# A change to a kernel

A Trainium2 kernel in raw Bass. Each change is traced through the code before it is run; then its result is given, and at the end why.

## The inputs

From the reference program:

~~~python
kernel_name = 'mk_conv_preact_d4_conv_nchw256_r4_36ddb8'
~~~

The reference program's inputs, by name, type and shape:

~~~text
x: float32 [32, 64, 56, 56]
L0_conv_W1: float32 [64, 64, 3, 3]
L0_conv_b1: float32 [64]
L0_conv_g1: float32 [64]
L0_conv_bb1: float32 [64]
L0_conv_W2: float32 [64, 64, 3, 3]
L0_conv_b2: float32 [64]
L0_conv_g2: float32 [64]
L0_conv_bb2: float32 [64]
L1_conv_bn1_g: float32 [64]
L1_conv_bn1_b: float32 [64]
L1_conv_bn1_m: float32 [64]
L1_conv_bn1_v: float32 [64]
L1_conv_conv1_w: float32 [64, 64, 3, 3]
L1_conv_bn2_g: float32 [64]
L1_conv_bn2_b: float32 [64]
L1_conv_bn2_m: float32 [64]
L1_conv_bn2_v: float32 [64]
L1_conv_conv2_w: float32 [64, 64, 3, 3]
L1_conv_threshold: float32 [1]
L2_conv_w1: float32 [32, 32, 3, 3]
L2_conv_w2: float32 [32, 32, 3, 3]
L2_conv_g1: float32 [32]
L2_conv_b1: float32 [32]
L2_conv_g2: float32 [64]
L2_conv_b2: float32 [64]
L2_conv_g3: float32 [32]
L2_conv_b3: float32 [32]
L3_conv_offset_w: float32 [18, 64, 3, 3]
L3_conv_deform_w: float32 [64, 64, 3, 3]
~~~

## The kernel

This version passes the check below. Parts that the changes do not touch are left out, as marked.

~~~python
from contextlib import ExitStack
import numpy as np
import concourse.bass as bass
from concourse import mybir
F32 = mybir.dt.float32
BF16 = mybir.dt.bfloat16
U32 = mybir.dt.uint32
ALU = mybir.AluOpType
ACT = mybir.ActivationFunctionType
AX_X = mybir.AxisListType.X
B, C, H, W = 32, 64, 56, 56
P = 128
HW = H * W
PAIRS = B // 2
ROWS = 8
CH = ROWS * W
NCH = H // ROWS
PW = W + 2
PADDED = (H + 2) * PW
TAPS = 9
# ... lines 21 to 28 left out
TY, TX = H + 2, W + 3
ENTRY = 2 * C
IMAGE_ENTRIES = TY * TX
TABLE_IMAGES = 4
PX_TILES = 2 * HW // P
SLOTS = 7
# ... lines 35 to 40 left out
def need(eng, sem, value):
    if not (isinstance(value, int) and value <= 0):
        eng.wait_ge(sem, value)
# ... lines 44 to 49 left out
        self.eng, self.sem, self.base, self.n, self.steps = eng, sem, turn * steps, 0, steps
# ... lines 51 to 56 left out
SC = 196
RC = 2 * SC
NR = HW // RC
# ... lines 60 to 64 left out
SCH = CH // 2
NS = HW // SCH
SUMS = 2 * NS
PART_ROWS = 64 + SUMS
# ... lines 69 to 90 left out
        mm = pe.matmul(ps[32 * q:32 * q + 32, bank, at:at + SC], select[:, k, :], source[:, c * SC:(c + 1) * SC],
                       start=(k == 0), stop=(k == ROUNDS - 1))
# ... lines 93 to 95 left out
        mm = pe.matmul(ps[:, bank, h * SC:(h + 1) * SC], ones[:, 2 * d + h, :], parts[:, :], start=True, stop=True)
# ... lines 97 to 105 left out
def chunk(j):
    return slice(j * CH, (j + 1) * CH)
def channel_sums(pe, out, select, source):
    for j in range(NS):
        mm = pe.matmul(out, select[:, j, :], source[:, j * SCH:(j + 1) * SCH], start=(j == 0), stop=(j == NS - 1))
# ... lines 111 to 113 left out
        mm = pe.matmul(out[:, h * SCH:(h + 1) * SCH], ones[:, 2 * j + h, :], parts[:, :], start=True, stop=True)
    return mm
def inner(pad):
    return pad.rearrange("p (y x) -> p y x", x=PW)[:, 1:H + 1, 1:W + 1]
def inner_rows(pad, j):
    return pad.rearrange("p (y x) -> p y x", x=PW)[:, 1 + ROWS * j:1 + ROWS * (j + 1), 1:W + 1]
def window(pad, j, tap):
    dy, dx = divmod(tap, 3)
    return pad.rearrange("p (y x) -> p y x", x=PW)[:, ROWS * j + dy:ROWS * (j + 1) + dy, dx:dx + W]
# ... lines 123 to 127 left out
def rows_of(ap):
    return ap.rearrange("p (y x) -> p y x", x=W)
class Kept:
    pass
class Scope:
    def __init__(self, nc, stack, prefix):
        self.nc, self.stack, self.prefix, self.sems = nc, stack, prefix, []
# ... lines 135 to 138 left out
    def sb(self, name, shape, dtype=F32):
        return self.stack.enter_context(self.nc.sbuf_tensor(self.prefix + name, shape, dtype))
    def ps(self, name, shape, dtype=F32):
        return self.stack.enter_context(self.nc.psum_tensor(self.prefix + name, shape, dtype))
    def sem(self, name):
        self.sems.append(self.nc.alloc_semaphore(self.prefix + name))
        return self.sems[-1]
# ... lines 146 to 156 left out
        spread = s.sb("spread", [PART_ROWS, NS * P])
        quad_ones = s.sb("quad_ones", [P, SLICES * P])
        max_one = s.sb("max_one", [1, 1])
        ps = s.ps("ps", [P, 8, 512])
# ... lines 161 to 278 left out
def l0_conv_phase(nc, k, first):
    weights = k.w01 if first else k.w02
# ... lines 281 to 283 left out
    with ExitStack() as stack:
# ... lines 285 to 295 left out
        parts_a, parts_b, high, middle = (s.sb(n, [P, SC], BF16) for n in ("parts_a", "parts_b", "high", "middle"))
        st = s.sb("st", [P, 6 * NCH])
        vstat = s.sb("vstat", [P, 6 * NR * PAIRS])
        mv = s.sb("mv", [P, 2])
        gm = s.sb("gm", [P, 8])
        zeros = s.sb("zeros", [TY, TX * ENTRY // 4]) if first else None
        ps = s.ps("ps", [P, 8, 512])
        CONV, SUM_A, SUM_B, SPREAD = (0, 1, 2, 3), 4, 5, (6, 7)
# ... lines 304 to 311 left out
        conv_done, u_ready, sums_b, fb_v, fb_a, factor_b, spread_b, out_ready, stats, stored = (
            s.sem(n) for n in ("conv_done", "u_ready", "sums_b", "fb_v", "fb_a", "factor_b", "spread_b",
                               "out_ready", "stats", "stored"))
        end_v, end_a, end_pe, last_factor = (s.sem(n) for n in ("end_v", "end_a", "end_pe", "last_factor"))
        blank, filled, passed = (s.sem(n) for n in ("blank", "filled", "passed"))
# ... lines 317 to 377 left out
                def normalise(n):
                    if first:
                        act.wait_ge(g_ready, 2 * n + 2)
                    else:
                        act.wait_ge(x_in, 16 * n + 16)
                    need(act, v_written, n * NR)
                    act.activation(tile[:, :], xt[:, :], ACT.Identity if first else ACT.Relu,
                                   bias=shift, scale=scale).then_inc(tile_ready, 1)
                    need(act, sums_a, n)
                    act.activation(square[:, :], xt[:, :], ACT.Square, bias=shift, scale=scale).then_inc(sq_ready, 1)
# ... lines 388 to 674 left out
def mixed_phase(nc, k):
    with ExitStack() as stack:
# ... lines 677 to 685 left out
        middle = s.sb("middle", [SUMS, SCH], BF16)
# ... lines 687 to 694 left out
        ps = s.ps("ps", [P, 8, 512])
        CONV, SUM, SPREAD, SMALL = (0, 1), (2, 3, 7), (4, 5), 6
        CONV2 = CONV + SUM + CONV
        N = NCH
# ... lines 699 to 725 left out
        with nc.Block() as block:
# ... lines 727 to 865 left out
            def _(pe):
# ... lines 867 to 923 left out
                def b_conv2(i, chunks):
                    w = k.q2[:, :].rearrange("p (t o) -> p t o", t=TAPS)
                    for j in chunks:
# ... lines 927 to 933 left out
                        for tap in range(TAPS):
                            mm = pe.matmul(ps[:, CONV2[j], 0:CH], w[:, tap, :], window(a2pad[:, :], j, tap),
# ... lines 936 to 942 left out
                def c_conv(i, chunks):
                    parts = [w[:, :].rearrange("p (t o) -> p t o", t=TAPS) for w in k.s1]
                    pe.wait_ge(signed, i + 1)
                    for j in chunks:
# ... lines 947 to 950 left out
                        for n in range(3 * TAPS):
                            mm = pe.matmul(ps[:, CONV[j % 2], 0:CH], parts[n % 3][:, n // 3, :],
# ... lines 953 to 966 left out
            def _(dve):
# ... lines 968 to 977 left out
                def a_start(i):
                    need(dve, sqx, i)
                    src = k.gn0[:, 2 * i:2 * i + 2] if isinstance(i, int) else k.gn0[:, bass.ds(i * 2, 2)]
# ... lines 981 to 1047 left out
                def a_x1(i):
# ... lines 1049 to 1052 left out
                    for j in range(N):
                        dve.wait_ge(x1_ready, i * N + (j + 1))
                        ins = dve.bn_stats(st1[:, 6 * j:6 * j + 6], x1t[:, chunk(j)])
# ... lines 1056 to 1100 left out
                def moments(i, j):
                    at = i * (6 * N) + 6 * j
# ... lines 1103 to 1162 left out
def sign_conv_phase(nc, k):
    with ExitStack() as stack:
# ... lines 1165 to 1171 left out
        gm = s.sb("gm", [P, 8])
        ps = s.ps("ps", [P, 8, 512])
        N, SMALL = NCH, 6
        x2_in, l_in, z_ready, x3_stored = ([s.sem(f"{n}{b}") for b in range(2)]
# ... lines 1176 to 1179 left out
        end_v, end_a, end_pe = s.sem("end_v"), s.sem("end_a"), s.sem("end_pe")
        def turns(eng, step):
# ... lines 1182 to 1184 left out
        def pipeline(eng, order):
            def step(m, b, ahead):
# ... lines 1187 to 1195 left out
        with nc.Block() as block:
            @block.sync
            def _(sp):
                def loads(m, b):
                    row = sp.snap(m * (2 * P) + b * P)
                    sp.wait_ge(x3_ready, m * 2 - (2 - b) + 1)
                    sp.dma_start(x2t[b][:, :], k.x2[bass.ds(row, P), :]).then_inc(x2_in[b], 16)
                    sp.dma_start(lt[b][:, :], k.l1[bass.ds(row, P), :]).then_inc(l_in[b], 16)
# ... lines 1204 to 1211 left out
            def _(pool):
                for pad in spad:
                    pool.memset(pad[:, :], 0.0).then_inc(bordered, 1)
                def store(m, b):
                    pool.wait_ge(x3_ready, m * 2 + (b + 1))
                    for img in range(2):
                        for g in range(2):
                            for h in range(2):
                                at = img * C + 32 * g + 16 * h
                                dst = k.x3s[bass.ds(m * 4 + (2 * b + img), 1), :, 2 * g + h, :].rearrange(
                                    "a i n -> (a i) n")
                                pool.dma_start(dst, x3[b][at:at + 16, :]).then_inc(x3_stored[b], 16)
                    pool.wait_ge(l2_ready, m * (2 * N) + (b + 1) * N)
                    for img in range(2):
                        for odd in range(2):
                            dst = k.l2[bass.ds(m * 4 + (2 * b + img), 1), odd, :, :].rearrange("a c n -> (a c) n")
                            at = 64 * odd + 32 * img
                            pool.dma_start(dst, l2[at:at + 32, :]).then_inc(l2_stored, 16)
                turns(pool, store)
                for b in range(2):
                    pool.wait_ge(x3_stored[b], 8 * 16 * PAIRS // 2)
            @block.scalar
            def _(act):
                act.wait_ge(bordered, 2)
                def affine(m, b):
# ... lines 1237 to 1239 left out
                    act.activation(zt[b][:, :], x2t[b][:, :], ACT.Identity, bias=co[:, 2 * b + 1:2 * b + 2],
                                   scale=co[:, 2 * b:2 * b + 1]).then_inc(z_ready[b], 1)
                def sign(m, b):
                    act.wait_ge(x3_ready, m * 2 + (b + 1))
                    need(act, conv, m * (2 * N) + (b - 1) * N)
                    act.activation(inner(spad[b][:, :]), rows_of(x3[b][:, :]), ACT.Sign).then_inc(signed, 1)
                def evacuate(chunks):
                    def part(m, b):
                        for j in chunks:
# ... lines 1249 to 1251 left out
                            act.activation(uc[:, n % 2, :], ps[:, n % 2, 0:SCH], ACT.Copy).then_inc(uc_ready, 1)
# ... lines 1253 to 1256 left out
                act.activation(gm[:, 5:6], gm[:, 4:5], ACT.Sqrt, bias=k.eps[:, :]).then_inc(end_a, 1)
            @block.tensor
            def _(pe):
                parts = [w[:, :].rearrange("p (t o) -> p t o", t=PAIR_TAPS) for w in k.s2]
                def step(m, b):
                    pe.wait_ge(signed, m * 2 + (b + 1))
                    for j in range(N):
                        n = b * N + j
                        need(pe, uc_ready, m * (2 * N) + (0 if n < 2 else n - 1))
                        for t in range(3 * PAIR_TAPS):
                            mm = pe.matmul(ps[:, n % 2, 0:SCH], parts[t % 3][:, t // 3, :],
                                           every_other_row(spad[b][:, :], j, t // 3),
                                           start=(t == 0), stop=(t == 3 * PAIR_TAPS - 1))
                        mm.then_inc(conv, 1)
                turns(pe, step)
                pe.wait_ge(end_v, 2)
                pe.matmul(ps[:, SMALL, 0:3], k.p4[:, :], st[:, 0:3], start=True, stop=True).then_inc(end_pe, 1)
            @block.vector
            def _(dve):
# ... lines 1276 to 1283 left out
                def normalise(m, b):
                    dve.wait_ge(z_ready[b], m + 1)
                    dve.wait_ge(l_in[b], m * 16 + 16)
                    need(dve, x3_stored[b], m * (8 * 16))
                    need(dve, signed, m * 2)
                    dve.scalar_tensor_tensor(x3[b][:, :], lt[b][:, :], k.bn3[:, 1:2], zt[b][:, :],
                                             ALU.mult, ALU.add).then_inc(x3_ready, 1)
# ... lines 1291 to 1320 left out
                c.then(dve.tensor_tensor(k.bn4[:, 0:1], k.prm[:, 19:20], gm[:, 6:7], ALU.mult))
                c.then(dve.tensor_tensor(gm[:, 7:8], gm[:, 0:1], k.bn4[:, 0:1], ALU.mult))
                c.then(dve.tensor_tensor(k.bn4[:, 1:2], k.prm[:, 20:21], gm[:, 7:8], ALU.subtract))
                c.end()
def deform_phase(nc, io, k):
# ... lines 1326 to 1339 stand in the diff
        s = Scope(nc, stack, "e_")
        g = s.sb("g", [P, SLOTS, TAPS * CORNERS])
# ... lines 1342 to 1363 stand in the diff
                               "st_s", "mm_s", "gn_s", "sd_s", "pad_ready"))
# ... lines 1365 to 1372 stand in the diff
        x3_back, stored = s.sem("x3_back"), s.sem("stored")
# ... lines 1374 to 1379 stand in the diff
                for dst, name in ((base, "c_base"), (index_base, "c_index"), (w_off, "w3_off"), (w_def, "w3_def")):
                    sp.dma_start(dst[:, :], io[name]).then_inc(const_in, 16)
                def prepare(n):
                    row = n * P if isinstance(n, int) else sp.snap(n * P)
                    img = n * 2 if isinstance(n, int) else sp.snap(n * 2)
                    if not isinstance(n, int):
                        pause(sp, step, n * STEPS, passed)
                        pause(sp, x3_stored, n * 16, passed)
                        pause(sp, pad_ready, n, passed)
                        pause(sp, x3_used, n - 1, passed)
                    sp.dma_start(x3t[:, :], k.x2[bass.ds(row, P), :]).then_inc(x2_in, 16)
                    for b in range(2):
                        sp.dma_start(tmp[b * C:b * C + 32, :].rearrange("c (q n) -> c q n", q=2),
                                     k.l2[bass.ds(img + b, 1), :, :, :].rearrange("a q c n -> (a c) q n")
                                     ).then_inc(l4_in, 16)
                    row = n * P if isinstance(n, int) else sp.snap(n * P)
                    sp.wait_ge(x3_step, n * 5 + 4)
                    sp.dma_start(tmp[:, :], k.x3s_rows[bass.ds(row, P), :]).then_inc(s_in, 16)
# ... lines 1398 to 1407 stand in the diff
                    row = p * P if isinstance(p, int) else sp.snap(p * P)
                    pause(sp, step, PAIRS * STEPS if last else p * STEPS + 2 * STEPS, passed)
                    pause(sp, x3_stored, 16 * PAIRS if last else p * 16 + 32, passed)
                    pause(sp, pad_ready, PAIRS if last else p + 2, passed)
                    if last:
                        sp.wait_ge(x3_used, p)
                    sp.dma_start(x3t[:, :], k.x3[bass.ds(row, P), :]).then_inc(x3_back, 16)
                    row = p * P if isinstance(p, int) else sp.snap(p * P)
                    sp.wait_ge(x3_used, p + 1)
                    sp.dma_start(io["out"][bass.ds(row, P), :], big[:, :]).then_inc(stored, 16)
# ... lines 1418 to 1424 left out
            def _(pool):
                pool.memset(pad[:, :], 0.0).then_inc(cleared, 1)
                pool.memset(rt[:, :], 0.0).then_inc(cleared, 1)
                table = k.table.rearrange("b y x c -> (b y x c)").rearrange("(n c) -> n c", c=CORNERS)
                def gather(slot):
                    for tap in range(TAPS):
                        pool.indirect_dma_start(
                            out=g[:, slot, tap * CORNERS:(tap + 1) * CORNERS], out_offset=None, in_=table,
                            in_offset=bass.IndirectOffsetOnAxis(ap=index_slots[:, slot, tap:tap + 1], axis=1),
                        ).then_inc(gathered[slot], 16)
                for slot in range(SLOTS):
                    pool.wait_ge(index_ready, slot + 1)
# ... lines 1437 to 1508 stand in the diff
                pair(PAIRS - 1, PAIRS - 2, None)
                finish(PAIRS - 1)
# ... lines 1511 to 1546 stand in the diff
                            if lo < hi:
                                rows = slice(32 * b, 32 * b + 2 * TAPS)
                                to = b * HW + lo - t * P
                                mm = pe.matmul(ps[to:to + hi - lo, PREP[half], col * 2 * TAPS:(col + 1) * 2 * TAPS],
# ... lines 1551 to 1591 stand in the diff
                pair(PAIRS - 1, None)
            @block.vector
            def _(dve):
                by_tap = lambda buffer, width: buffer.rearrange("p (n w) -> p n w", w=width)
                dve.memset(table_half[:, :], 0.0).then_inc(half_ready, 1)
# ... lines 1597 to 1613 left out
                def statistics(n):
                    dve.wait_ge(x3_step, n * 5 + 5)
                    for j in range(N):
                        ins = dve.bn_stats(st[:, 6 * j:6 * j + 6], x3t[:, chunk(j)])
                    ins.then_inc(st_s, 1)
                    pause(dve, st_s, n * 2 + 1, passed)
                    dve.bn_aggr(mv[:, :], st[:, :]).then_inc(st_s, 1)
                def moments(n):
                    c = Chain(dve, gn_s, n, 4)
                    dve.wait_ge(mm_s, n + 1)
                    c.then(dve.tensor_copy(gm[:, 0:3], ps[:, SMALL, 0:3]))
                    c.then(dve.scalar_tensor_tensor(gm[:, 4:5], gm[:, 2:3], gm[:, 2:3], gm[:, 1:2], ALU.mult, ALU.add))
                def scale(n):
                    c = Chain(dve, gn_s, n, 4)
                    c.n = 2
                    dve.wait_ge(sd_s, n + 1)
                    c.then(dve.reciprocal(gm[:, 6:7], gm[:, 5:6]))
                    dve.scalar_tensor_tensor(gm[:, 7:8], gm[:, 0:1], -1.0, gm[:, 6:7], ALU.mult,
                                             ALU.mult).then_inc(gn_s, 1)
                def positions(n, part):
# ... lines 1634 to 1636 left out
                    w4 = by_tap(w_next[:, :], 4)
                    if part == 0:
                        for half, (lo, hi) in enumerate(((0, 25), (25, PX_TILES))):
                            cols = slice(lo * 2 * TAPS, hi * 2 * TAPS)
                            dve.wait_ge(off_turned, n * 2 + (half + 1))
# ... lines 1642 to 1664 left out
                def hand_over(n):
# ... lines 1666 to 1670 left out
                    else:
                        dve.tensor_copy(index_now[:, K3:K3 + GK], index_next[:, 0:GK]).then_inc(switched, 1)
                        pause(dve, switched, n * 3, passed)
                def between(n, at_tile):
                    if at_tile == X3_AT:
                        x3_parts(n)
                    elif at_tile == X3_SUM_AT:
                        x3_sum(n)
                    elif at_tile == STATS_AT:
                        statistics(n)
                    elif at_tile == MOMENTS_AT:
                        moments(n)
                    elif at_tile == SCALE_AT:
                        scale(n)
                    elif POSITIONS_AT <= at_tile < POSITIONS_AT + STEPS // 2:
# ... lines 1686 to 1691 stand in the diff
                        dve.wait_ge(out_ready, p * len(BLOCKS) + len(BLOCKS))
                        for j in range(N):
                            ins = dve.bn_stats(sty[:, 6 * j:6 * j + 6], big[:, chunk(j)])
                        ins.then_inc(final_v, 1)
                        pause(dve, final_v, p * 3 + 1, passed)
                        c.n = 1
                        c.then(dve.bn_aggr(fin[:, 0:2], sty[:, :]))
                    elif part == 1:
                        dve.wait_ge(final_a, p * 2 + 1)
                        c.n = 2
                        c.then(dve.tensor_tensor(fin[:, 3:4], fin[:, 0:1], fin[:, 2:3], ALU.add))
                    else:
                        dve.wait_ge(final_a, p * 2 + 2)
# ... lines 1705 to 1751 stand in the diff
                        if behind is not None and FINISH_AT <= at_tile < FINISH_AT + 3:
                            finish(behind, at_tile - FINISH_AT)
                        if ahead is not None:
                            between(ahead, at_tile)
# ... lines 1756 to 1778 left out
        k.pg, k.pd, k.ident = (s.sb(n, [P, P]) for n in ("pg", "pd", "ident"))
        k.eps, k.bn4 = s.sb("eps", [P, 1]), s.sb("bn4", [P, 2])
# ... lines 1781 to 1806 left out
def layouts(inputs):
# ... lines 1808 to 1820 left out
    def taps_first(w):
        return np.ascontiguousarray(w.reshape(w.shape[0], w.shape[1], TAPS).transpose(1, 2, 0))
# ... lines 1823 to 1828 left out
    rows = a["L1_conv_conv1_w"].reshape(C, TAPS * C)
# ... lines 1830 to 1837 left out
            for i in range(32):
                full[inputs_at[32 * (o // 16) + i], :, outputs_at[o]] = t[i, :, o]
        out[f"w2{n}"] = twice(full) if n == 1 else both_rows(full)
    off = np.zeros((2, C, TAPS, C), np.float32)
# ... lines 1842 to 1850 stand in the diff
        if name == "L1_conv_threshold":
            prm[:, :, n] = v[0]
        elif name in ("L2_conv_g1", "L2_conv_b1"):
            prm[:, place[:32], n] = v
        elif name in ("L2_conv_g2", "L2_conv_b2"):
            prm[:, place, n] = v
        elif name in ("L2_conv_g3", "L2_conv_b3"):
# ... lines 1858 to 1862 left out
    img, c = p // C, p % C
# ... lines 1864 to 1867 left out
    spread = np.zeros((PART_ROWS, NS * P), np.float32)
# ... lines 1869 to 1874 left out
    for n in range(ROUNDS):
        for m in range(3):
            quad_sel[p, n, 8 * m + 2 * n + img] = 1.0
        for q in range(QUADS):
            for h in range(2):
                rows = (quad == q) & (part < 3) & (row == 2 * n + h)
# ... lines 1881 to 1885 left out
    group = same & (c[:, None] // 2 == c[None, :] // 2)
# ... lines 1887 to 1893 left out
    for at in range(0, P, 32):
# ... lines 1895 to 1900 left out
    tap = np.arange(TAPS)[None, None, :]
# ... lines 1902 to 1920 left out
~~~

## The check

Each version is built for the chip and then run in the instruction-level simulator with its race detector on. The run must end, and the outputs must be finite and agree with the reference within bounds. A version can fail by a data race, a semaphore race, a deadlock, NaN or inf, wrong values, a read of memory that it has not written, or a refusal by the build. The simulator fills memory that was never written with NaN and refuses most reads of bytes that still belong to an earlier tile.

## Change 1, to the kernel above

~~~diff
--- before.py
+++ after.py
@@ -1326,14 +1326,13 @@
     K3 = PX_TILES * TAPS
     GK = SLOTS * TAPS
     N = NCH
-    BATCHES = tuple((lo, lo + 3) for lo in range(0, TAPS, 3))
-    BOUNDS = (0, 7, 13, 19, 25, 31, 37, 43, PX_TILES)
-    BLOCKS = tuple(zip(BOUNDS, BOUNDS[1:]))
-    LONGEST, MIDDLE = 7, PX_TILES // 2
-    QUARTER = P // 4
-    ROW_TURNS = H // ROWS
-    FINISH_AT, X3_AT, X3_SUM_AT, STATS_AT, MOMENTS_AT, SCALE_AT, POSITIONS_AT = 4, 8, 10, 11, 13, 15, 34
-    MEANS_BLOCK, ROWS_BLOCK, OFFSETS_BLOCK, TURN_BLOCK = 1, 2, 3, 4
+    MIDDLE = PX_TILES // 2
+    BLOCKS = tuple((t, t + 4) for t in range(0, MIDDLE, 4)) + ((MIDDLE, MIDDLE + 1),) + tuple(
+        (t, t + 4) for t in range(MIDDLE + 1, PX_TILES, 4))
+    DUOS = TAPS // 2
+    FINISH_AT, X3_AT, X3_SUM_AT, STATS_AT, MEANS_AT, MOMENTS_AT, ROOT_AT, SCALE_AT, PAD_AT = 2, 6, 8, 9, 9, 11, 12, 13, 14
+    ROWS_AT, OFFSETS_AT, TURN_AT, POSITIONS_AT = 15, 23, 31, 36
+    ROW_TURNS, TURN_TILES = H // 4, 13
     OFF_ROWS = 32 + 2 * TAPS
     STEPS = 16
     with ExitStack() as stack:
@@ -1342,22 +1341,24 @@
         index_slots = s.sb("index_slots", [P, SLOTS, TAPS], U32)
         index_next, index_now = s.sb("index_next", [P, K3], U32), s.sb("index_now", [P, K3 + GK], U32)
         w_next, w_now = s.sb("w_next", [P, K3 * 4]), s.sb("w_now", [P, K3 * 4])
-        turned = s.sb("turned", [P, 2, TAPS * 2, LONGEST * QUARTER])
+        sums = s.sb("sums", [P, SLOTS, TAPS * C])
+        corners = s.sb("corners", [P, 2, (DUOS + 1) * 4 * P])
         x3t, tmp = s.sb("x3t", [P, HW]), s.sb("tmp", [P, HW])
         pad = s.sb("pad", [P, PADDED])
         big = s.sb("big", [P, HW])
-        rt = s.sb("rt", [P, (H + 3) * C])
+        rt = s.sb("rt", [W, 2 * (H + 3) * C])
         base, index_base = s.sb("base", [P, 2 * K3]), s.sb("index_base", [P, K3])
         table_half = s.sb("table_half", [P, 1])
-        w_off, w_def = s.sb("w_off", [P, TAPS * C]), s.sb("w_def", [P, TAPS * 2 * P])
+        w_off, w_def = s.sb("w_off", [P, TAPS * C]), s.sb("w_def", [P, (DUOS + 1) * C])
         st, mv, gm = s.sb("st", [P, 6 * N]), s.sb("mv", [P, 2]), s.sb("gm", [P, 8])
         sty, fin = s.sb("sty", [P, 6 * N]), s.sb("fin", [P, 8])
         coord, floor_, frac = (tmp[:, n * 2 * K3:(n + 1) * 2 * K3] for n in range(3))
         flat = tmp[:, 6 * K3:7 * K3]
         ps = s.ps("ps", [P, 8, 512])
-        OUT, PREP, HALF, WEIGHTS = (0, 1, 2, 3), (4, 5), 6, 7
+        TURN, ODD_OUT, PREP = (0, 1), 2, (3, 4)
         SMALL = PREP[1]
-        RING = PREP + OUT
+        vector_ps = ps[:, 5:8, :].rearrange("p b n -> p (b n)")
+        half, weights = vector_ps[:, 0:TAPS * 2 * C], vector_ps[:, TAPS * 2 * C:TAPS * 2 * C + GK * 4]
         padv = pad[:, :].rearrange("p (y x) -> p y x", x=PW)
         (const_in, cleared, x2_in, l4_in, s_in, x3_step, x3_stored, st_s, mm_s, gn_s, sd_s, pad_ready) = (
             s.sem(n) for n in ("const_in", "cleared", "x2_in", "l4_in", "s_in", "x3_step", "x3_stored",
@@ -1365,8 +1366,9 @@
         (rows_turned, rt_ready, off_conv, off_ready, off_turned, step, index_ready) = (
             s.sem(n) for n in ("rows_turned", "rt_ready", "off_conv", "off_ready", "off_turned",
                                "coord_step", "index_ready"))
-        (weighted, joined, added, summed, passed, out_done, out_ready) = (
-            s.sem(n) for n in ("weighted", "joined", "added", "summed", "passed", "out_done", "out_ready"))
+        (weighted, joined, added, passed, turned, duos_ready, odd_ready, out_done, out_ready) = (
+            s.sem(n) for n in ("weighted", "joined", "added", "passed", "turned", "duos_ready", "odd_ready",
+                               "out_done", "out_ready"))
         (final_v, final_a, x3_used, switched, table_stored, w_loaded) = (
             s.sem(n) for n in ("final_v", "final_a", "x3_used", "switched", "table_stored", "w_loaded"))
         half_ready = s.sem("half_ready")
@@ -1374,6 +1376,12 @@
         gathered = [s.sem(f"gathered{n}") for n in range(SLOTS)]
         def at(buffer, start, width):
             return buffer[:, start:start + width] if isinstance(start, int) else buffer[:, bass.ds(start, width)]
+        def block_of(at_tile):
+            return max(n for n, (lo, hi) in enumerate(BLOCKS) if lo <= at_tile)
+        def odd_half(n):
+            return slice(C, P) if BLOCKS[n][0] <= MIDDLE else slice(0, C)
+        def odd_column(at_tile):
+            return P if at_tile == MIDDLE else (at_tile - BLOCKS[block_of(at_tile)][0]) * P
         with nc.Block() as block:
             @block.sync
             def _(sp):
@@ -1398,10 +1406,10 @@
                     sp.wait_ge(x3_step, n * 5 + 5)
                     sp.dma_start(k.x3[bass.ds(row, P), :], x3t[:, :]).then_inc(x3_stored, 16)
                     img = n * 2 % TABLE_IMAGES if isinstance(n, int) else sp.snap((n % 2) * 2)
-                    sp.wait_ge(rt_ready, n * ROW_TURNS + ROW_TURNS)
+                    sp.wait_ge(rt_ready, n * (H // 4) + H // 4)
                     for b in range(2):
-                        src = bass.AP(tensor=rt, offset=b * C * (H + 3) * C,
-                                      ap=[[(H + 3) * C, W], [C, TY], [1, ENTRY]])
+                        src = bass.AP(tensor=rt, offset=b * (H + 3) * C,
+                                      ap=[[2 * (H + 3) * C, W], [C, TY], [1, ENTRY]])
                         dst = k.table[bass.ds(img + b, 1), :, 1:W + 1, :].rearrange("a y x c -> x (a y) c")
                         sp.dma_start(dst, src).then_inc(table_stored, 16)
                 def finish(p, last=False):
@@ -1437,72 +1445,86 @@
                     gather(slot)
                 with pool.Fori(1, PAIRS * GROUPS) as r:
                     for slot in range(SLOTS):
-                        pool.wait_ge(summed, (r - 1) * SLOTS + (slot + 1))
+                        pool.wait_ge(added, (r - 1) * SLOTS + (slot + 1))
                         pause(pool, index_ready, r * SLOTS + (slot + 1), passed)
                         gather(slot)
             @block.scalar
             def _(act):
-                def root(n):
-                    act.wait_ge(gn_s, n * 4 + 2)
-                    act.activation(gm[:, 5:6], gm[:, 4:5], ACT.Sqrt, bias=k.eps[:, :]).then_inc(sd_s, 1)
-                def normalise(n):
-                    act.wait_ge(gn_s, n * 4 + 4)
-                    act.wait_ge(cleared, 2)
-                    need(act, off_conv, n * N)
-                    act.activation(inner(pad[:, :]), rows_of(x3t[:, :]), ACT.Identity, bias=gm[:, 7:8],
-                                   scale=gm[:, 6:7]).then_inc(pad_ready, 1)
-                def columns(n):
+                def columns(n, turns):
                     need(act, table_stored, n * 32)
-                    for q in range(ROW_TURNS):
+                    by_row = rt[:, :].rearrange("p (i y c) -> p y i c", i=2, c=C)
+                    for q in turns:
                         act.wait_ge(rows_turned, n * ROW_TURNS + (q + 1))
-                        act.activation(rt[:, (1 + ROWS * q) * C:(1 + ROWS * q + ROWS) * C],
-                                       ps[:, RING[q % len(RING)], :], ACT.Copy).then_inc(rt_ready, 1)
-                def offsets(n):
-                    act.wait_ge(x3_stored, n * 16 + 16)
-                    for j in range(N):
+                        act.activation(by_row[:, 1 + 4 * q:5 + 4 * q, :, :],
+                                       ps[0:W, PREP[q % 2], :].rearrange("p (y i c) -> p y i c", y=4, i=2),
+                                       ACT.Copy).then_inc(rt_ready, 1)
+                def between(n, at_tile):
+                    if at_tile == ROOT_AT:
+                        act.wait_ge(gn_s, n * 4 + 2)
+                        act.activation(gm[:, 5:6], gm[:, 4:5], ACT.Sqrt, bias=k.eps[:, :]).then_inc(sd_s, 1)
+                    elif at_tile == PAD_AT:
+                        act.wait_ge(gn_s, n * 4 + 4)
+                        act.wait_ge(cleared, 2)
+                        need(act, off_conv, n * N)
+                        act.activation(inner(pad[:, :]), rows_of(x3t[:, :]), ACT.Identity, bias=gm[:, 7:8],
+                                       scale=gm[:, 6:7]).then_inc(pad_ready, 1)
+                    elif ROWS_AT < at_tile <= ROWS_AT + ROW_TURNS // 2:
+                        q = 2 * (at_tile - ROWS_AT - 1)
+                        columns(n, (q, q + 1))
+                    elif OFFSETS_AT < at_tile <= OFFSETS_AT + N:
+                        j = at_tile - OFFSETS_AT - 1
+                        if j == 0:
+                            act.wait_ge(x3_stored, n * 16 + 16)
                         act.wait_ge(off_conv, n * N + (j + 1))
-                        act.activation(x3t[0:OFF_ROWS, chunk(j)], ps[0:OFF_ROWS, RING[j % len(RING)], 0:CH],
+                        act.activation(x3t[0:OFF_ROWS, chunk(j)], ps[0:OFF_ROWS, PREP[j % 2], 0:CH],
                                        ACT.Copy).then_inc(off_ready, 1)
+                def tile(p, at_tile):
+                    n = block_of(at_tile)
+                    lo, hi = BLOCKS[n]
+                    wide = (hi - lo) * P
+                    copy = corners[:, n % 2, :]
+                    act.wait_ge(turned, p * PX_TILES + (at_tile + 1))
+                    if at_tile == lo:
+                        need(act, out_done, p * len(BLOCKS) + (n if n == 0 else n - 1))
+                    act.activation(copy[:, 0:DUOS * 4 * P].rearrange("p (d x) -> p d x", d=DUOS)[
+                                       :, :, (at_tile - lo) * P:(at_tile - lo + 1) * P],
+                                   ps[:, TURN[at_tile % 2], :].rearrange("p (d x) -> p d x", d=DUOS),
+                                   ACT.Copy).then_inc(duos_ready, 1)
+                    if at_tile == hi - 1:
+                        rows, first = odd_half(n), odd_column(lo)
+                        act.activation(copy[rows, DUOS * 4 * P:DUOS * 4 * P + wide],
+                                       ps[rows, ODD_OUT, first:first + wide], ACT.Copy).then_inc(odd_ready, 1)
                 def block_out(p, n):
                     lo, hi = BLOCKS[n]
                     act.wait_ge(out_done, p * len(BLOCKS) + (n + 1))
                     if n == 0:
                         need(act, stored, p * 16)
-                    for q in range(4):
-                        middle = MIDDLE + (1 if q < 2 else 0)
-                        for img, a, b in ((0, lo, min(hi, middle)), (1, max(lo, middle), hi)):
-                            if a < b:
-                                half = slice(img * C, img * C + C)
-                                first = a * P + q * QUARTER - img * HW
-                                to = bass.AP(tensor=big, offset=img * C * HW + first,
-                                             ap=[[HW, C], [P, b - a], [1, QUARTER]])
-                                come = ps[half, OUT[q], (a - lo) * QUARTER:(b - lo) * QUARTER]
-                                ins = act.activation(to, come.rearrange("p (t x) -> p t x", x=QUARTER), ACT.Copy)
+                    for img in range(2):
+                        first, last = max(lo * P, img * HW), min(hi * P, img * HW + HW)
+                        if first < last:
+                            rows = slice(img * C, img * C + C)
+                            ins = act.activation(big[rows, first - img * HW:last - img * HW],
+                                                 ps[rows, ODD_OUT, 0:last - first], ACT.Copy)
                     ins.then_inc(out_ready, 1)
                 def finish(p):
                     act.wait_ge(final_v, p * 3 + 2)
                     act.activation(fin[:, 2:3], fin[:, 1:2], ACT.Sqrt, scale=HW / (HW - 1.0)).then_inc(final_a, 1)
                     act.wait_ge(final_v, p * 3 + 3)
                     act.activation(fin[:, 4:5], fin[:, 3:4], ACT.Sigmoid).then_inc(final_a, 1)
-                def prepare(n):
-                    root(n)
-                    normalise(n)
-                    columns(n)
-                    offsets(n)
                 def pair(p, behind, ahead):
-                    if behind is not None:
-                        finish(behind)
-                    for n in range(len(BLOCKS)):
+                    for at_tile in range(PX_TILES):
+                        tile(p, at_tile)
+                        n = block_of(at_tile)
+                        if behind is not None and at_tile == FINISH_AT:
+                            finish(behind)
+                        if at_tile in (MIDDLE, PX_TILES - 1):
+                            block_out(p, n)
+                        elif at_tile == BLOCKS[n][0] and n > 0 and BLOCKS[n - 1][0] != MIDDLE:
+                            block_out(p, n - 1)
                         if ahead is not None:
-                            if n == MEANS_BLOCK:
-                                root(ahead)
-                                normalise(ahead)
-                            elif n == ROWS_BLOCK:
-                                columns(ahead)
-                            elif n == OFFSETS_BLOCK:
-                                offsets(ahead)
-                        block_out(p, n)
-                prepare(0)
+                            between(ahead, at_tile)
+                for at_tile in range(PX_TILES):
+                    between(0, at_tile)
                 pair(0, None, 1)
                 with act.Fori(1, PAIRS - 1) as p:
                     pair(p, p - 1, p + 1)
@@ -1511,36 +1533,31 @@
             @block.tensor
             def _(pe):
                 w_o = w_off[:, :].rearrange("p (t o) -> p t o", t=TAPS)
-                w_d = w_def[:, :].rearrange("p (t o) -> p t o", o=P)
+                w_d = w_def[:, :].rearrange("p (t o) -> p t o", o=C)
                 pe.wait_ge(const_in, 4 * 16)
-                def means(n):
-                    pe.wait_ge(st_s, n * 2 + 2)
-                    pe.matmul(ps[:, SMALL, 0:2], k.pg[:, :], mv[:, :], start=True, stop=True)
-                    pe.matmul(ps[:, SMALL, 2:3], k.pd[:, :], mv[:, 0:1], start=True, stop=True).then_inc(mm_s, 1)
-                def columns(n):
-                    pe.wait_ge(pad_ready, n + 1)
-                    need(pe, step, n * STEPS)
-                    for q in range(ROW_TURNS):
-                        if q >= len(RING):
-                            pe.wait_ge(rt_ready, n * ROW_TURNS + (q - len(RING) + 1))
-                        for y in range(ROWS):
-                            at = (1 + ROWS * q + y) * PW + 1
-                            for b in range(2):
-                                mm = pe.matmul(ps[b * C:(b + 1) * C, RING[q % len(RING)], y * C:(y + 1) * C],
-                                               pad[:, at:at + C], k.ident[:, b * C:(b + 1) * C], start=True, stop=True)
+                def columns(n, turns):
+                    if turns[0] == 0:
+                        pe.wait_ge(pad_ready, n + 1)
+                        need(pe, step, n * STEPS)
+                    for q in turns:
+                        if q >= 2:
+                            pe.wait_ge(rt_ready, n * ROW_TURNS + (q - 1))
+                        for y in range(4):
+                            mm = pe.matmul(ps[0:W, PREP[q % 2], y * P:(y + 1) * P],
+                                           padv[:, 1 + 4 * q + y, 1:W + 1], k.ident[:, :], start=True, stop=True)
                         mm.then_inc(rows_turned, 1)
-                def offsets(n):
-                    pe.wait_ge(rt_ready, n * ROW_TURNS + ROW_TURNS)
-                    for j in range(N):
-                        if j >= len(RING):
-                            pe.wait_ge(off_ready, n * N + (j - len(RING) + 1))
-                        for tap in range(TAPS):
-                            mm = pe.matmul(ps[0:C, RING[j % len(RING)], 0:CH], w_o[:, tap, :], window(pad[:, :], j, tap),
-                                           start=(tap == 0), stop=(tap == TAPS - 1))
-                        mm.then_inc(off_conv, 1)
-                def turn_offsets(n):
+                def offsets(n, j):
+                    if j < 2:
+                        pe.wait_ge(rt_ready, n * ROW_TURNS + ROW_TURNS)
+                    else:
+                        pe.wait_ge(off_ready, n * N + (j - 1))
+                    for tap in range(TAPS):
+                        mm = pe.matmul(ps[0:C, PREP[j % 2], 0:CH], w_o[:, tap, :], window(pad[:, :], j, tap),
+                                       start=(tap == 0), stop=(tap == TAPS - 1))
+                    mm.then_inc(off_conv, 1)
+                def turn_offsets(n, tiles):
                     pe.wait_ge(off_ready, n * N + N)
-                    for t in range(PX_TILES):
+                    for t in tiles:
                         half, col = divmod(t, 25)
                         runs = [(b, max(t * P - b * HW, 0), min((t + 1) * P - b * HW, HW)) for b in range(2)]
                         for b, lo, hi in runs:
@@ -1551,41 +1568,62 @@
                                                x3t[rows, lo:hi], k.ident[rows, rows], start=True, stop=True)
                         if t in (24, PX_TILES - 1):
                             mm.then_inc(off_turned, 1)
-                def block_products(p, n):
+                def between(n, at_tile):
+                    if at_tile == MEANS_AT:
+                        pe.wait_ge(st_s, n * 2 + 2)
+                        pe.matmul(ps[:, SMALL, 0:2], k.pg[:, :], mv[:, :], start=True, stop=True)
+                        pe.matmul(ps[:, SMALL, 2:3], k.pd[:, :], mv[:, 0:1], start=True, stop=True).then_inc(mm_s, 1)
+                    elif ROWS_AT <= at_tile < ROWS_AT + ROW_TURNS // 2:
+                        q = 2 * (at_tile - ROWS_AT)
+                        columns(n, (q, q + 1))
+                    elif OFFSETS_AT <= at_tile < OFFSETS_AT + N:
+                        offsets(n, at_tile - OFFSETS_AT)
+                    elif TURN_AT <= at_tile < TURN_AT + 4:
+                        lo = (at_tile - TURN_AT) * TURN_TILES
+                        turn_offsets(n, range(lo, min(lo + TURN_TILES, PX_TILES)))
+                def tile(p, at_tile):
+                    n = block_of(at_tile)
+                    slot = at_tile % SLOTS
+                    pe.wait_ge(added, p * PX_TILES + (at_tile + 1))
+                    need(pe, duos_ready, p * PX_TILES + (at_tile - 1 if at_tile else 0))
+                    for d in range(DUOS):
+                        pe.transpose(ps[:, TURN[at_tile % 2], d * P:(d + 1) * P],
+                                     sums[:, slot, d * P:(d + 1) * P], k.ident[:, :])
+                    if at_tile == BLOCKS[n][0]:
+                        need(pe, odd_ready, p * len(BLOCKS) + n)
+                        if at_tile in (0, MIDDLE + 1):
+                            need(pe, out_ready, p * len(BLOCKS) + n)
+                    first = odd_column(at_tile)
+                    pe.matmul(ps[odd_half(n), ODD_OUT, first:first + P], sums[:, slot, DUOS * P:DUOS * P + C],
+                              k.ident[:, :], start=True, stop=True).then_inc(turned, 1)
+                def products(p, n):
                     lo, hi = BLOCKS[n]
-                    wide = (hi - lo) * QUARTER
-                    pe.wait_ge(summed, p * PX_TILES + hi)
+                    copy = corners[:, n % 2, :]
+                    pe.wait_ge(duos_ready, p * PX_TILES + hi)
+                    pe.wait_ge(odd_ready, p * len(BLOCKS) + (n + 1))
                     need(pe, out_ready, p * len(BLOCKS) + n)
-                    for step_ in range(TAPS * 2):
-                        for q in range(4):
-                            rows = slice(q * QUARTER, (q + 1) * QUARTER)
-                            mm = pe.matmul(ps[:, OUT[q], 0:wide], w_d[rows, step_, :], turned[rows, n % 2, step_, 0:wide],
-                                           start=(step_ == 0), stop=(step_ == TAPS * 2 - 1))
+                    for img in range(2):
+                        first, last = max(lo * P, img * HW), min(hi * P, img * HW + HW)
+                        if first < last:
+                            out = ps[img * C:img * C + C, ODD_OUT, 0:last - first]
+                            for d in range(DUOS + 1):
+                                rows = slice(0, P) if d < DUOS else odd_half(n)
+                                at_column = d * 4 * P + first - lo * P
+                                mm = pe.matmul(out, w_d[rows, d, :], copy[rows, at_column:at_column + last - first],
+                                               start=(d == 0), stop=(d == DUOS))
                     mm.then_inc(out_done, 1)
-                def prepare(n):
-                    means(n)
-                    columns(n)
-                    offsets(n)
-                    turn_offsets(n)
                 def pair(p, ahead):
-                    for n in range(len(BLOCKS)):
+                    for at_tile in range(PX_TILES):
+                        tile(p, at_tile)
+                        n = block_of(at_tile)
+                        if at_tile in (MIDDLE, PX_TILES - 1):
+                            products(p, n)
+                        elif at_tile == BLOCKS[n][0] and n > 0 and BLOCKS[n - 1][0] != MIDDLE:
+                            products(p, n - 1)
                         if ahead is not None:
-                            if n == MEANS_BLOCK:
-                                means(ahead)
-                            elif n == ROWS_BLOCK:
-                                pe.wait_ge(out_ready, p * len(BLOCKS) + n)
-                                columns(ahead)
-                            elif n == OFFSETS_BLOCK:
-                                pe.wait_ge(out_ready, p * len(BLOCKS) + n)
-                                offsets(ahead)
-                            elif n == TURN_BLOCK:
-                                turn_offsets(ahead)
-                            if n == ROWS_BLOCK:
-                                pe.wait_ge(rt_ready, ahead * ROW_TURNS + ROW_TURNS)
-                            elif n == OFFSETS_BLOCK:
-                                pe.wait_ge(off_ready, ahead * N + N)
-                        block_products(p, n)
-                prepare(0)
+                            between(ahead, at_tile)
+                for at_tile in range(PX_TILES):
+                    between(0, at_tile)
                 pair(0, 1)
                 with pe.Fori(1, PAIRS - 1) as p:
                     pair(p, p + 1)
@@ -1686,6 +1724,12 @@
                         positions(n, at_tile - POSITIONS_AT)
                         if at_tile == POSITIONS_AT + STEPS // 2 - 1:
                             hand_over(n)
+                def issue(slot, start):
+                    dve.tensor_copy(index_slots[:, slot, :], at(index_now, start, TAPS)).then_inc(index_ready, 1)
+                def switch(turn):
+                    dve.tensor_copy(index_now[:, 0:K3], index_next[:, :]).then_inc(switched, 1)
+                    dve.tensor_copy(w_now[:, :], w_next[:, :]).then_inc(switched, 1)
+                    dve.wait_ge(switched, turn * 3 + 2)
                 def finish(p, part):
                     c = Chain(dve, final_v, p, 3)
                     if part == 0:
@@ -1705,47 +1749,34 @@
                         dve.wait_ge(x3_back, p * 16 + 16)
                         dve.scalar_tensor_tensor(big[:, :], big[:, :], fin[:, 4:5], x3t[:, :],
                                                  ALU.mult, ALU.add).then_inc(x3_used, 1)
-                def issue(slot, start):
-                    dve.tensor_copy(index_slots[:, slot, :], at(index_now, start, TAPS)).then_inc(index_ready, 1)
-                def switch(turn):
-                    dve.tensor_copy(index_now[:, 0:K3], index_next[:, :]).then_inc(switched, 1)
-                    dve.tensor_copy(w_now[:, :], w_next[:, :]).then_inc(switched, 1)
-                    dve.wait_ge(switched, turn * 3 + 2)
                 def turn(p, at_tile, last):
                     group, slot = divmod(at_tile, SLOTS)
                     r = p * GROUPS + group
                     t = p * PX_TILES + at_tile
-                    block = max(n for n, (lo, hi) in enumerate(BLOCKS) if lo <= at_tile)
-                    lo, hi = BLOCKS[block]
                     if slot == 0:
-                        dve.tensor_copy(ps[:, WEIGHTS, 0:GK * 4],
-                                        w_now[:, group * GK * 4:(group + 1) * GK * 4]).then_inc(w_loaded, 1)
+                        dve.tensor_copy(weights, w_now[:, group * GK * 4:(group + 1) * GK * 4]).then_inc(w_loaded, 1)
                         dve.wait_ge(w_loaded, r + 1)
-                    if at_tile == lo:
-                        need(dve, out_done, p * len(BLOCKS) + (block - 1))
                     dve.wait_ge(gathered[slot], r * (16 * TAPS) + 16 * TAPS)
                     if not last or group < GROUPS - 1:
                         issue(slot, group * GK + (GK + slot * TAPS))
                     sides = g[:, slot, :].rearrange("p (k s n c) -> p k s n c", s=2, n=2, c=C)
-                    w4 = ps[:, WEIGHTS, slot * TAPS * 4:(slot + 1) * TAPS * 4].rearrange(
-                        "p (k s n) -> p k s n", s=2, n=2)
-                    spread = lambda a, b, side: w4[:, a:b, side, :].unsqueeze(3).broadcast_to([P, b - a, 2, C])
-                    left = sides[:, :, 0, :, :]
-                    dve.tensor_tensor(left, left, spread(0, TAPS, 0), ALU.mult).then_inc(weighted, 1)
-                    for n, (a, b) in enumerate(BATCHES):
-                        upper, lower = left[:, a:b, 0, :], left[:, a:b, 1, :]
-                        half = ps[:, HALF, 0:(b - a) * 2 * C].rearrange("p (k n c) -> p k n c", n=2, c=C)
-                        need(dve, added, t * 3 + n)
-                        dve.tensor_tensor(half, sides[:, a:b, 1, :, :], spread(a, b, 1), ALU.mult).then_inc(weighted, 1)
-                        dve.wait_ge(weighted, t * 4 + (n + 2))
-                        dve.tensor_tensor(upper, upper, half[:, :, 0, :], ALU.add).then_inc(joined, 1)
-                        dve.tensor_tensor(half[:, :, 1, :], lower, half[:, :, 1, :], ALU.add).then_inc(joined, 1)
-                        dve.wait_ge(joined, t * 6 + (2 * n + 2))
-                        dve.tensor_tensor(upper, upper, half[:, :, 1, :], ALU.add).then_inc(added, 1)
-                    dve.wait_ge(added, t * 3 + 3)
-                    to = turned[:, block % 2, :, (at_tile - lo) * QUARTER:(at_tile - lo + 1) * QUARTER]
-                    dve.transpose(to.rearrange("p (k h) x -> p k h x", h=2),
-                                  left[:, :, 0, :].rearrange("p k (h x) -> p k h x", x=QUARTER)).then_inc(summed, 1)
+                    w4 = weights[:, slot * TAPS * 4:(slot + 1) * TAPS * 4].rearrange("p (k s n) -> p k s n", s=2, n=2)
+                    spread = lambda side: w4[:, :, side, :].unsqueeze(3).broadcast_to([P, TAPS, 2, C])
+                    left, right = sides[:, :, 0, :, :], half.rearrange("p (k n c) -> p k n c", n=2, c=C)
+                    upper, lower = left[:, :, 0, :], left[:, :, 1, :]
+                    need(dve, added, t)
+                    dve.tensor_tensor(right, sides[:, :, 1, :, :], spread(1), ALU.mult).then_inc(weighted, 1)
+                    dve.tensor_tensor(left, left, spread(0), ALU.mult).then_inc(weighted, 1)
+                    dve.wait_ge(weighted, t * 2 + 2)
+                    dve.tensor_tensor(upper, upper, right[:, :, 0, :], ALU.add).then_inc(joined, 1)
+                    dve.tensor_tensor(right[:, :, 1, :], lower, right[:, :, 1, :], ALU.add).then_inc(joined, 1)
+                    if isinstance(t, int):
+                        need(dve, turned, t - SLOTS + 1)
+                    else:
+                        dve.wait_ge(turned, (p - 1) * PX_TILES + (PX_TILES + at_tile - SLOTS + 1))
+                    dve.wait_ge(joined, t * 2 + 2)
+                    dve.tensor_tensor(sums[:, slot, :].rearrange("p (k c) -> p k c", c=C), upper, right[:, :, 1, :],
+                                      ALU.add).then_inc(added, 1)
                 def pair(p, behind, ahead):
                     for at_tile in range(PX_TILES):
                         turn(p, at_tile, ahead is None)
@@ -1842,9 +1873,10 @@
     for b in range(2):
         off[b, :, :, 32 * b:32 * b + 2 * TAPS] = taps_first(a["L3_conv_offset_w"])
     out["w3_off"] = off.reshape(P, TAPS * C)
-    d = taps_first(a["L3_conv_deform_w"]).reshape(2, 32, TAPS, C).transpose(1, 2, 0, 3)
-    d = np.stack([d, d], 3).reshape(32, TAPS * 2 * P)
-    out["w3_def"] = np.concatenate([d, d, d, d])
+    d = taps_first(a["L3_conv_deform_w"]).transpose(1, 0, 2)
+    duos = d[:TAPS - 1].reshape(TAPS // 2, P, C)
+    odd = np.concatenate([d[TAPS - 1], d[TAPS - 1]])[None]
+    out["w3_def"] = np.concatenate([duos, odd]).transpose(1, 0, 2).reshape(P, -1)
     prm = np.zeros((2, C, len(PARAMS)), np.float32)
     for n, name in enumerate(PARAMS):
         v = a[name]
~~~

### Trace

1. The hunks, in the diff's order.
 - Constants: BLOCKS, MIDDLE, DUOS, the *_AT schedule, ROW_TURNS = 14, TURN_TILES = 13.
 - Allocations: `turned` the buffer goes; `sums`, `corners` come; `rt` becomes [56, 2*59*64], `w_def` becomes [P, 320]. PSUM: TURN = banks 0,1; ODD_OUT = 2; PREP = 3,4; `vector_ps` = banks 5 to 7.
 - Semaphores: `summed` goes; `turned`, `duos_ready`, `odd_ready` come. Helpers: `block_of`, `odd_half`, `odd_column`.
 - SP: table store count and the new `rt` stride.
 - Pool: the gather waits on `added`.
 - ACT: `columns`, `between`, `tile`, `block_out`, `pair`.
 - PE: `columns`, `offsets`, `turn_offsets`, `between`, `tile`, `products`, `pair`.
 - DVE: `issue` and `switch` move; `turn` is rewritten to end in `sums`.
 - Host: `w3_def` has four duos and one doubled odd tap.

2. Space. CORNERS is in an omitted line; 4*C = 256 fits the `sides` rearrange (s=2, n=2, c=C). Bytes per partition: g 64512, index_slots 252, index_next 1764, index_now 2016, w_next and w_now 14112, sums 16128, corners 20480, x3t and tmp 25088, pad 13456, big 12544, rt 30208, base 3528, index_base 1764, table_half 4, w_off 2304, w_def 1280, small ones 408. The sum is 209848. pg, pd, ident, eps and bn4 add 1548, giving 211396. The Trainium skill (SBUF) gives about 208 KiB usable, 212992 bytes. That leaves about 1,400 bytes at most for the kept tensors whose lines are left out. It fits as printed, tightly; the rest cannot be formed.

3. PSUM. `half` takes 1152 floats, `weights` 252: 1404 of 1536 in banks 5 to 7. Could a Vector instruction have two PSUM inputs, which the Trainium skill (PSUM) says reads the second as zeros? `right` = sides * weights: one. `left` = left * weights: one. Both joins: `upper` or `lower` in SBUF with `right` in PSUM: one. The final add reads `upper` and `right[:, :, 1, :]`: one. Legal.

4. DVE ordering in `turn`. Tile t waits `added` t before rewriting `right`, `weighted` 2t+2 before the joins, `joined` 2t+2 before the final add. Tile 0: 0, 2, 2. Tile 24: 24, 50, 50. Writing `sums[slot]` waits `turned` t-6, the count after tile t-7, the last reader of that slot; tile 7 waits 1. The symbolic form gives (p-1)*49 + 49 + at_tile - 6, the same. The gather for round r waits (r-1)*7 + slot + 1, the tile that used the slot. These close.

5. Turning. PE `tile` writes bank t%2 after `duos_ready` t-1, so ACT has read tile t-2. ACT waits `turned` t+1, set by the last PE matmul of the tile; matmuls complete in order by the Trainium skill (TensorE). ACT writes `corners[n % 2]` after `out_done` n-1, meaning block n-2 has been consumed. Block 1 at tile 4 waits 0; block 2 at tile 8 waits 1, given by `products(0)` at tile 4. Closed so far.

6. Does bank 2 mix accumulation groups? For blocks starting at or below 24 the odd tap goes to partitions 64 to 127 and image 0 output to 0 to 63, which are different quadrants. In the middle block image 1 output is in rows 64 to 127, columns 0 to 63, and the odd tap in columns 128 to 255; it was copied out before `products`, through `odd_ready`. No group is cut open.

7. Prologue. PE columns run at at_tile 15 to 21, ACT at 16 to 22; PE turn q waits `rt_ready` q-1. At at_tile 16 turn 2 waits 1 and turn 3 waits 2; ACT at its own 16 supplies 1 and 2. Offsets: PE 23 to 29, ACT 24 to 30; j = 2 waits `off_ready` 1, supplied at ACT 24. `turn_offsets` ranges are 0-12, 13-25, 26-38, 39-48, so t = 24 and 48 signal once each. The prologue passes.

8. The blocks by hand. PX_TILES = 2*3136/128 = 49, so MIDDLE = 24. `range(0, 24, 4)` gives blocks 0 to 5: (0,4) ... (20,24). Block 6 is (24,25). `range(25, 49, 4)` gives blocks 7 to 12: (25,29) ... (45,49). There are 13 blocks.

9. Is every block given to `products` once? PE `pair` has `if at_tile in (MIDDLE, PX_TILES - 1): products(p, n)`, then `elif at_tile == BLOCKS[n][0] and n > 0 and BLOCKS[n - 1][0] != MIDDLE: products(p, n - 1)`.
 - Tiles 4, 8, 12, 16, 20: blocks 0, 1, 2, 3, 4.
 - Tile 24: n = 6. The first branch is taken and runs `products(p, 6)`. The `elif`, which would name block 5, is not evaluated.
 - Tile 25: n = 7 and BLOCKS[6][0] is MIDDLE, so nothing.
 - Tiles 29, 33, 37, 41, 45: blocks 7 to 11. Tile 48: block 12.
 Block 5 is never handed over. ACT has the same two branches, so `block_out(p, 5)` is missing too.

10. Does this hang or only leave `big` unwritten? For p = 0 at tile 24 PE enters `products(0, 6)`. `duos_ready` 25 and `odd_ready` 7 are reachable: ACT `tile(0, 24)` needs `turned` 25 and `need(act, out_done, 5)`; five products have run. Then `need(pe, out_ready, p * len(BLOCKS) + n)` asks for 6. `out_ready` is raised only by `block_out`, and ACT has run blocks 0 to 4: value 5. The next increment is in ACT's `block_out(0, 6)`, which first does `act.wait_ge(out_done, 7)`; `out_done` is 5. PE waits for ACT and ACT waits for PE. `need` skips only integers at or below 0, so 6 is a real wait.

11. Could something else raise either semaphore? `out_done` is raised only by `products`, and `out_ready` only by `block_out`. DVE goes on until tile 32, where `sums` needs `turned` 26, and stops there as PE completed 25. Nothing frees the pair.

12. Remaining places. In `rt`, the memset covers 56 partitions and every column before `cleared` 2; ACT reaches its first write after that wait. The `src` pattern steps one row of 2*59*64 in dim 0, which is legal. `w3_def` rows 0-63 and 64-127 hold taps 2d and 2d+1, matching `sums` columns d*128 onward; the odd block is doubled for either half.

13. Weighing. The hang at tile 24 of the first pair comes on every schedule. The unwritten part of `big` would come later and is not reached. A space refusal would be met earlier but only if omitted kept tensors exceed that small margin, which nothing printed shows. The forecast is a deadlock between PE and ACT on `out_ready` 6 and `out_done` 7.

Verdict before the run: it deadlocks (chance of passing: 3 in 100).

### Result

The version deadlocked.

~~~text
DeadlockException: Deadlock detected!
simulate(): machine quiescent with 42 timeline(s) still parked — deadlock:
  core 0 I-10914: parked on SemWait { wait: SyncWait { sync_type: semaphore, id: 117, ant_name: Some("e_coord_step"), wait_mode: sem_ge_reg, wait_value: None, wait_reg: Some("SP_tmp_10911") }, receive_overhead_ns: 0 }
  core 0 I-11294: parked on SemWait { wait: SyncWait { sync_type: semaphore, id: 121, ant_name: Some("e_added"), wait_mode: sem_ge_reg, wait_value: None, wait_reg: Some("Pool_tmp_11290") }, receive_overhead_ns: 8 }
  core 0 I-11558: parked on SemWait { wait: SyncWait { sync_type: semaphore, id: 126, ant_name: Some("e_out_done"), wait_mode: sem_ge_imm, wait_value: Some(7), wait_reg: None }, receive_overhead_ns: 8 }
  core 0 I-12723: parked on SemWait { wait: SyncWait { sync_type: semaphore, id: 127, ant_name: Some("e_out_ready"), wait_mode: sem_ge_imm, wait_value: Some(6), wait_reg: None }, receive_overhead_ns: 29 }
[cut]
~~~

## Trying a fix

Step 9 found it: block 5 gets neither `products` nor `block_out`. As step 10 counts, `e_out_ready` 6 is PE's wait and `e_out_done` 7 is ACT's. The parked `e_coord_step` and `e_added` register waits of SP and Pool follow; the message is cut. Both engines must take block 5 before block 6.

~~~diff
--- before.py
+++ after.py
@@ -1519,4 +1519,6 @@
                             finish(behind)
                         if at_tile in (MIDDLE, PX_TILES - 1):
+                            if at_tile == MIDDLE:
+                                block_out(p, n - 1)
                             block_out(p, n)
                         elif at_tile == BLOCKS[n][0] and n > 0 and BLOCKS[n - 1][0] != MIDDLE:
@@ -1618,4 +1620,6 @@
                         n = block_of(at_tile)
                         if at_tile in (MIDDLE, PX_TILES - 1):
+                            if at_tile == MIDDLE:
+                                products(p, n - 1)
                             products(p, n)
                         elif at_tile == BLOCKS[n][0] and n > 0 and BLOCKS[n - 1][0] != MIDDLE:
~~~

At tile 24 `products(0, 5)` needs `out_ready` 5 and raises `out_done` to 6; `block_out(0, 5)` then raises `out_ready` to 6, which frees `products(0, 6)` and `out_done` 7. Each pair now counts 13 on both semaphores. ACT may read bank 2 rows 64 to 127 while block 5 is written to rows 0 to 63, which are different quadrants. No space is added. The second half of the tiles and the later pairs have not run, so a hidden race or wrong value remains possible. Chance of passing: 80 in 100.

The patched version read memory that it had not written, or went out of bounds.

~~~text
RuntimeError: Attempt to read data for sbuf tensor e_index_now (id: 140) accessed memory that's potentially conflicting with
  - d_lt0 (line 140, 
~~~

### A second try, on top of the first

The run gets past the deadlock of the first try, and a second fault that it hid now shows. Simulator data for `e_index_now` is refused as still possibly that of `d_lt0`; the message is cut there. `K3` is 441 and `GK` 63. `turn` at tile 42, group 6 slot 0, calls `issue(0, 441)`, the first read of `index_now[:, K3:K3 + GK]`. The printed writer is `hand_over`, run at `POSITIONS_AT + STEPS // 2 - 1`, after that tile's `turn`. The change moved `POSITIONS_AT` from 34 to 36, so it comes at tile 43, after the read. Pair 0 likely meets words there that `hand_over` has not written yet, and later pairs would take the wrong pair's indices. The hand-over must end by tile 41, so `POSITIONS_AT` may be at most 34. Moving `issue` instead could disturb the slot counts.

~~~diff
--- before.py
+++ after.py
@@ -1332,5 +1332,5 @@
     DUOS = TAPS // 2
     FINISH_AT, X3_AT, X3_SUM_AT, STATS_AT, MEANS_AT, MOMENTS_AT, ROOT_AT, SCALE_AT, PAD_AT = 2, 6, 8, 9, 9, 11, 12, 13, 14
-    ROWS_AT, OFFSETS_AT, TURN_AT, POSITIONS_AT = 15, 23, 31, 36
+    ROWS_AT, OFFSETS_AT, TURN_AT, POSITIONS_AT = 15, 23, 31, 34
     ROW_TURNS, TURN_TILES = H // 4, 13
     OFF_ROWS = 32 + 2 * TAPS
~~~

With 34, the eight parts fill tiles 34 to 41, and the tail is written before tile 42 reads it. Part 0 now waits for `off_turned` at tile 34, where PE turns its last ten tiles; of DVE, PE needs only `added` 35 there, which `turn(34)` has already raised, so no cycle forms. `off_ready` is complete by ACT's tile 30. No space or count changes. The left-out parts of `positions` and `hand_over`, and the later pairs' races and values, remain the risk. Chance of passing: 84 in 100.

The patched version passed the check.

The run confirms both patches together: every block reaches `products` and `block_out`, the tail is there when read, and the outputs agree within bounds. The patched version was not run on a chip. The two calls and `POSITIONS_AT` 34 cure the faults and keep the new schedule. What is given up is slack: the last `turn_offsets` and `positions` part 0 now share tile 34, where the change had put them two tiles apart, at 34 and 36. No printed line needs another mend.

## Why change 1 failed

The rule of the first fault comes from the code: a wait needs an increment that does not lie behind it, and here the increment that each engine waited for lay behind the other engine's own wait. Before the change every block ran through `for n in range(len(BLOCKS))`, so none could be skipped. A chip would hang too (not run).

The rule of the second fault is that a write placed after a read in the same engine's order cannot serve that read; a write placed before it serves it once the write has completed. `turn` comes before `between` in DVE's `pair`, so the hand-over of tile t serves reads from tile t + 1 on. Tile 43 reads the tail too early as well, for its `turn` also precedes the hand-over. With the old `POSITIONS_AT` the hand-over came after tile 41, before the first turn of group 6. The `pause` on `switched` in `hand_over` waits for the write to complete, but no wait makes `issue` come after the hand-over; only the constant does. A chip would not refuse the read: it would take whatever the words held as indices.

The trace in hindsight. The forecast of a deadlock was right, and steps 9 and 10 decided it. The space sum in step 2 rested on left-out kept tensors; the simulation having started settles that the build accepted it. Step 11's stop of DVE at tile 32 on `turned` 26 agrees with the code, but the message is cut and does not show that wait. The trace missed the second fault: it did not follow `POSITIONS_AT` to `hand_over`, which at 36 comes after tiles 42 and 43 have read the handed-over indices. The deadlock at tile 24 hid it, and the first try's run brought it out. The later pairs' schedule was not traced; the patched version passed over it.

To carry over. When a loop hands over the previous block at the next block's first tile and the current one at special tiles, list the blocks handed over, and check a one-tile block where both conditions hold at once under `if`/`elif`. When a schedule constant moves, find the first read of what each moved part writes.
